# A change to a kernel

A Trainium2 kernel in raw Bass. Each change is traced through the code before it is run; then its result is given, and at the end why.

## The inputs

From the reference program:

~~~python
kernel_name = 'mk_flamingo_gated_d1_seqx_r4_d77ec5'
~~~

The reference program's inputs, by name, type and shape:

~~~text
x: float32 [4, 512, 512]
itok_BxS_13_99985: int32 [4, 512]
ctx_2048: float32 [4, 512, 512]
g_xattn: float32 [1]
g_ffn: float32 [1]
L0_ffn_w_gate: float32 [2048, 512]
L0_ffn_w_up: float32 [2048, 512]
L0_ffn_w_down: float32 [512, 2048]
~~~

## The kernel

This version passes the check below. Parts that the changes do not touch are left out, as marked.

~~~python
from contextlib import ExitStack
import concourse.bass as bass
from concourse import mybir
F32 = mybir.dt.float32
F32R = mybir.dt.float32r
BF16 = mybir.dt.bfloat16
I32 = mybir.dt.int32
ALU = mybir.AluOpType
ACT = mybir.ActivationFunctionType
AX_X = mybir.AxisListType.X
P = 128
T = 2048
D = 512
F = 2048
E = 4
NT = T // P
DC = D // P
FC = F // P
NQ = F // 512
VOCAB = 25000
PER_EXPERT = VOCAB // E
NI = NT + E - 1
N_LEAD = NT - 3
LN_EPS = 1e-5
Q_EPS = 1e-5
QB = 128.0
MAGIC = 12582912.0
HAD_SCALE = float(F) ** -0.5
C_ID, C_H, C_TRI, C_ONE, C_IOTA = 0, P, 2 * P, 3 * P, 4 * P
C_TOK, C_ROW = 5 * P, 5 * P + NT
C_PART, C_N = 5 * P + 2 * NT, 5 * P + 2 * NT + 4
def ds(i, n=1):
    return bass.ds(i, n)
class Steps:
    def __init__(self, eng, sem, base=0):
        self.eng, self.sem, self.base, self.n = eng, sem, base, 0
    def did(self, ins):
        ins.then_inc(self.sem, 1)
        self.n += 1
        return self.n
    def wait(self, number=None):
        self.eng.wait_ge(self.sem, self.base + (self.n if number is None else number))
def gated_moe_bitnet_kernel(nc, x, ids, ctxt, wgate, wup, wdown, gates, consts, out):
    with ExitStack() as persistent:
        def sb(name, shape, dt, stack=persistent):
            return stack.enter_context(nc.sbuf_tensor(name, shape, dt))
        def sem(name):
            return persistent.enter_context(nc.semaphore(name))
        cst = sb("cst", [P, C_N], F32)
        ident = cst[:, C_ID:C_ID + P]
        had = cst[:, C_H:C_H + P]
        ident_bf = sb("ident_bf", [P, P], BF16)
        xs = sb("xs", [P, NT, D], F32)
        wq = sb("wq", [P, 3, DC * F], BF16)
# ... lines 55 to 75 left out
        relu_top = sb("relu_top", [P, 1], F32)
        minus_127 = sb("minus_127", [P, P], BF16)
        down_sum = sb("down_sum", [P, D], BF16)
# ... lines 79 to 83 left out
        up_s = sb("up_s", [P, NT], F32)
# ... lines 85 to 133 left out
        mixed = sb("mixed", [P, 2, FC, P], F32, late)
        mT = sb("mT", [P, 2, 4, P], F32, late)
        y = sb("y", [P, 2, F], F32, late)
        yq = sb("yq", [P, 2, F], BF16, late)
        yqT = sb("yqT", [P, 2, 4, P], BF16, late)
# ... lines 139 to 141 left out
        yrec = sb("yrec", [P, 2], F32, late)
        yqs = sb("yqs", [P, 2], F32, late)
        out_s = sb("out_s", [P, NT], F32, late)
        res = sb("res", [P, 2, D], F32, late)
        late.close()
        bank = [persistent.enter_context(nc.psum_tensor(f"bank{b}", [P, 512], F32)) for b in range(8)]
        ps_xT, ps_h, ps_aT, ps_y, ps_rank, ps_order, ps_wsum = (bank[b] for b in (0, 1, 2, 3, 4, 5, 6))
        ps_gate, ps_up, ps_mT, ps_had, ps_yT, ps_down, ps_xqT = bank[0], (bank[1], bank[2]), *bank[3:8]
        yT_bf = ps_yT[:, :].bitcast(BF16).rearrange("p (b m) -> p b m", m=P)
        xqT_bf = ps_xqT[:, 0:D // 2].bitcast(BF16).rearrange("p (b m) -> p b m", m=P)
        in_small = sem("in_small")
        in_slot = [sem(f"in_slot{c}") for c in range(4)]
        gathered = [sem(f"gathered{t}") for t in range(4)]
# ... lines 155 to 165 left out
        wclip_set, wq_set = sem("wclip_set"), sem("wq_set")
# ... lines 167 to 169 left out
        down_sum_done, down_sum_set, top_set = sem("down_sum_done"), sem("down_sum_set"), sem("top_set")
        xqT_done, xqT_set = sem("xqT_done"), sem("xqT_set")
        gate_done, up_done, sg_set, prod_set = sem("gate_done"), sem("up_done"), sem("sg_set"), sem("prod_set")
        mixed_set, mT_done, mT_set = sem("mixed_set"), sem("mT_done"), sem("mT_set")
        had_done, y_set = sem("had_done"), sem("y_set")
        yqs_set, yround_set, yq_set = sem("yqs_set"), sem("yround_set"), sem("yq_set")
        yT_done, yqT_set, down_done, res_set = sem("yT_done"), sem("yqT_set"), sem("down_done"), sem("res_set")
        stored = [sem("stored0"), sem("stored1")]
        res_free = sem("res_free")
        block = persistent.enter_context(nc.Block())
        W_DRAM = (wgate, wup, wdown)
        @block.sync
        def _(sp):
            sp.dma_start(idt[:, :], ids).then_inc(in_small, 16)
            sp.dma_start(cst[:, :], consts).then_inc(in_small, 16)
            sp.dma_start(gate_in[:, :], gates).then_inc(in_small, 16)
            for e in range(E):
                sp.dma_start(stage[:, e, :], ctxt[:, e, :]).then_inc(in_slot[e], 16)
            for w in range(3):
                for c in range(4):
                    if w == 0:
                        sp.wait_ge(ct_lo_set, c + 1)
                    else:
                        sp.wait_ge(wq_set, 4 * (w - 1) + c + 1)
                    sp.dma_start(stage[:, c, :], W_DRAM[w][:, c, :]).then_inc(in_slot[c], 16)
# ... lines 195 to 201 left out
            def gather(t):
                pool.indirect_dma_start(out=xs[:, t, :], out_offset=None, in_=x,
                                        in_offset=bass.IndirectOffsetOnAxis(ap=order[:, t:t + 1], axis=0),
                                        bounds_check=T - 1).then_inc(gathered[min(t, 3)], 16)
            def item_scale(k, n):
                b = k % 2
                pool.wait_ge(stats_set, k + 1)
                nc.gpsimd.tensor_scalar(item_var[:, b:b + 1], item_mv[:, b, 1:2], 1.0, LN_EPS, ALU.mult,
                                        ALU.add).then_inc(pool_step, 1)
                pool.wait_ge(pool_step, n + 1)
                nc.gpsimd.tensor_tensor(item_rstd[:, b:b + 1], item_var[:, b:b + 1], neg_half[:, :],
                                        ALU.pow).then_inc(rstd_set, 1)
                return n + 1
# ... lines 215 to 223 left out
            def ffn_scale(t, n):
                b = t % 2
                pool.wait_ge(fstats_set, t + 1)
                nc.gpsimd.tensor_scalar(ffn_var[:, b:b + 1], ffn_mv[:, b, 1:2], 1.0, LN_EPS, ALU.mult,
                                        ALU.add).then_inc(pool_step, 1)
                pool.wait_ge(pool_step, n + 1)
                nc.gpsimd.tensor_tensor(ffn_rstd[:, b:b + 1], ffn_var[:, b:b + 1], neg_half[:, :],
                                        ALU.pow).then_inc(pool_step, 1)
                pool.wait_ge(pool_step, n + 2)
                nc.gpsimd.tensor_scalar(ffn_shift[:, b:b + 1], ffn_mv[:, b, 0:1], ffn_rstd[:, b:b + 1], -1.0,
                                        ALU.mult, ALU.mult).then_inc(frstd_set, 1)
                return n + 2
            def ffn_factors(t):
                b = t % 2
                pool.wait_ge(xamax_set, t + 1)
                if t >= 2:
                    pool.wait_ge(sg_set, NQ * (t - 1))
                nc.gpsimd.tensor_scalar(gate_s[:, b:b + 1], xamax[:, b:b + 1], gate_c[:, :], 1.0, ALU.mult, ALU.mult)
                nc.gpsimd.tensor_scalar(up_s[:, t:t + 1], xamax[:, b:b + 1], up_c[:, :], 1.0, ALU.mult,
                                        ALU.mult).then_inc(factors_set, 1)
# ... lines 244 to 263 left out
        def _(pe):
            def f32_transposes(bank_, src, done):
                for c in range(4):
                    last = nc.tensor.transpose(bank_[:, c * P:(c + 1) * P], src(c), ident)
                last.then_inc(done, 1)
# ... lines 269 to 280 left out
            def expert_of(k):
                return pe.value_load(exp_tab[0:1, ds(k)], min_val=0, max_val=E - 1)
            def product(bank_, lhs_hi, lhs_lo, e, done):
                last = None
                for c in range(DC):
                    cols = slice(c * P, (c + 1) * P)
                    for n, (l, r) in enumerate(((lhs_hi, ct_hi), (lhs_hi, ct_lo), (lhs_lo, ct_hi))):
                        last = nc.tensor.matmul(bank_[:, :], l[:, cols], r[:, ds(e * DC + c), :],
                                                start=(c == 0 and n == 0), stop=(c == DC - 1 and n == 2))
                last.then_inc(done, 1)
            def x_transposes(k, b):
                pe.wait_ge(xn_set, k + 1)
                f32_transposes(ps_xT, lambda c: xn[:, b, c * P:(c + 1) * P], xT_done)
            def up_product(k, b, first=False):
                e = expert_of(k)
                pe.wait_ge(xT_hi_set, k + 1)
                pe.wait_ge(xT_lo_set, k + 1)
                if not first:
                    pe.wait_ge(act_set, k)
                product(ps_h, xT_hi[:, :], xT_lo[:, :], e, h_done)
            def a_transposes(k):
                pe.wait_ge(act_set, k + 1)
                f32_transposes(ps_aT, lambda c: act[:, c * P:(c + 1) * P], aT_done)
            def down_product(k):
                e = expert_of(k)
                pe.wait_ge(aT_hi_set, k + 1)
                pe.wait_ge(aT_lo_set, k + 1)
                product(ps_y, aT_hi[:, :], aT_lo[:, :], e, y_done)
# ... lines 309 to 315 left out
            with pe.Fori(0, 3) as w:
                for i in range(6):
                    k = w * 6 + (i + 1)
                    up_product(k, (i + 1) % 2)
                    if i == 2:
                        pe.wait_ge(wabs_set, w * 4 + 4)
                        nc.tensor.matmul(ps_wsum[:, 0:4], cst[:, C_ONE:C_ONE + P],
                                         wabs[:, :], start=True, stop=True).then_inc(wsum_done, 1)
                    x_transposes(k + 1, i % 2)
                    down_product(k - 1)
                    a_transposes(k)
            down_product(NI - 1)
            def x_int_transposes(t, b):
                pe.wait_ge(xq_set, t + 1)
                for c in range(DC):
                    last = nc.tensor.transpose(xqT_bf[:, c, :], xq[:, b, c * P:(c + 1) * P], ident_bf[:, :])
                last.then_inc(xqT_done, 1)
            def body(t, b, gu=True, had_=True, down=True, down_last=True, xt=True):
                for n in range(NQ):
                    y_quarter = down if n >= 2 else down_last
                    m = (n - 2) % NQ
                    q_down = (t - 3) * NQ + (n - 2)
                    if had_:
                        if n % 2 == 0:
                            pe.wait_ge(mixed_set, (t - 2) * 2 + (n // 2 + 1))
                        f32_transposes(ps_mT, lambda c: mixed[:, b, 4 * n + c, :], mT_done)
                    if y_quarter:
                        pe.wait_ge(yq_set, q_down + 1)
                        for g in range(4):
                            block_ = m * 4 + g
                            last = nc.tensor.transpose(yT_bf[:, g, :],
                                                       yq[:, 1 - b if n >= 2 else b, block_ * P:(block_ + 1) * P],
                                                       ident_bf[:, :])
                        last.then_inc(yT_done, 1)
                    if gu:
                        if n == 0:
                            pe.wait_ge(xqT_set, t + 1)
                        q = t * NQ + n
                        if not (isinstance(q, int) and q == 0):
                            pe.wait_ge(sg_set, q)
                        for c in range(DC):
                            last = nc.tensor.matmul(ps_gate[:, :], xqT[:, b, c, :],
                                                    wq[:, 0, c * F + 512 * n:c * F + 512 * (n + 1)],
                                                    start=(c == 0), stop=(c == DC - 1))
                        last.then_inc(gate_done, 1)
                        if not (isinstance(q, int) and q < 2):
                            pe.wait_ge(prod_set, q - 1)
                        for c in range(DC):
                            last = nc.tensor.matmul(ps_up[n % 2][:, :], xqT[:, b, c, :],
                                                    wq[:, 1, c * F + 512 * n:c * F + 512 * (n + 1)],
                                                    start=(c == 0), stop=(c == DC - 1))
                        last.then_inc(up_done, 1)
                    if xt and n == 3:
                        x_int_transposes(t + 1, 1 - b)
                    if had_:
                        q = (t - 2) * NQ + n
                        pe.wait_ge(mT_set, q + 1)
                        if not (isinstance(q, int) and q == 0):
                            pe.wait_ge(y_set, q)
                        for c in range(4):
                            last = nc.tensor.matmul(ps_had[:, c * P:(c + 1) * P], mT[:, n % 2, c, :], had,
                                                    start=True, stop=True)
                        last.then_inc(had_done, 1)
                    if y_quarter:
                        pe.wait_ge(yqT_set, q_down + 1)
                        if m == 0:
                            if not (isinstance(t, int) and t == 3):
                                pe.wait_ge(res_set, t - 3)
                            nc.tensor.matmul(ps_down[:, :], minus_127[:, :], down_sum[:, :], start=True, stop=False)
                        for g in range(4):
                            block_ = m * 4 + g
                            last = nc.tensor.matmul(ps_down[:, :], yqT[:, m % 2, g, :],
                                                    wq[:, 2, block_ * D:(block_ + 1) * D],
                                                    start=False, stop=(m == 3 and g == 3))
                        last.then_inc(down_done, 1)
            pe.wait_ge(id_bf_set, 1)
            x_int_transposes(0, 0)
            pe.wait_ge(wq_set, 12)
            for t in range(4):
                body(t, t % 2, had_=t >= 2, down=t >= 3, down_last=False)
                if t == 0:
                    for g in range(FC):
                        last = nc.tensor.matmul(ps_down[:, :], ident_bf[:, :], wq[:, 2, g * D:(g + 1) * D],
                                                start=(g == 0), stop=(g == FC - 1))
                    last.then_inc(down_sum_done, 1)
                    pe.wait_ge(down_sum_set, 1)
                    pe.wait_ge(top_set, 1)
            with pe.Fori(2, NT // 2 - 1) as pair:
                for b in range(2):
                    t = pair * 2
                    body(t + b, b)
            for t in range(NT - 2, NT + 4):
                body(t, t % 2, gu=t < NT, had_=t < NT + 2, down=t < NT + 3, xt=t < NT - 1)
        @block.scalar
        def _(act_e):
            act_e.wait_ge(in_small, 48)
            nc.scalar.activation(tanh_g[:, :], gate_in[:, :], ACT.Tanh).then_inc(tanh_done, 1)
            nc.scalar.activation(item_var[:, :], gate_in[:, :], ACT.Silu).then_inc(act_step, 1)
            for e in range(E):
                act_e.wait_ge(in_slot[e], 16)
                nc.scalar.activation(ct_hi[:, e * DC:(e + 1) * DC, :].rearrange("p c n -> p (c n)"), stage[:, e, :],
                                     ACT.Copy).then_inc(ct_hi_set, 1)
            def x_upper(k, b):
                act_e.wait_ge(xT_done, k + 1)
                nc.scalar.activation(xT_hi[:, :], ps_xT[:, :], ACT.Copy).then_inc(xT_hi_set, 1)
            def silu_h(k, first=False):
                act_e.wait_ge(h_done, k + 1)
                nc.scalar.activation(sil, ps_h[:, :], ACT.Silu).then_inc(sil_set, 1)
            def a_upper(k):
                act_e.wait_ge(aT_done, k + 1)
                nc.scalar.activation(aT_hi[:, :], ps_aT[:, :], ACT.Copy).then_inc(aT_hi_set, 1)
            def weight_abs(w, c):
                act_e.wait_ge(in_slot[c], w * 16 + 32)
                nc.scalar.activation(wq[:, 2, c * F:(c + 1) * F], stage[:, c, :], ACT.Abs,
                                     accum_out=wabs[:, c:c + 1]).then_inc(wabs_set, 1)
            def weight_round(w, c):
                act_e.wait_ge(wclip_set, w * 4 + (c + 1))
                act_e.wait_ge(ct_hi_set, E)
                nc.scalar.activation(wq[:, ds(w), c * F:(c + 1) * F].rearrange("p a n -> p (a n)"), stage[:, c, :], ACT.Copy,
                                     bias=-MAGIC).then_inc(wq_set, 1)
# ... lines 436 to 452 left out
            def x_int_evacuate(t, b):
                act_e.wait_ge(xqT_done, t + 1)
                nc.scalar.activation(xqT[:, b, :, :], xqT_bf[:, :, :], ACT.Copy).then_inc(xqT_set, 1)
            def to_integers(quarter, b):
                nc.scalar.activation(quarter, quarter, ACT.Copy, bias=MAGIC,
                                     scale=yqs[:, b:b + 1]).then_inc(yround_set, 1)
            def body(t, b, gu=True, had_=True, rnd=True, rnd_last=True, down=True, down_last=True, xt=True):
                for n in range(NQ):
                    if had_:
                        q = (t - 2) * NQ + n
                        act_e.wait_ge(mT_done, q + 1)
                        if not (isinstance(q, int) and q < 2):
                            act_e.wait_ge(had_done, q - 1)
                        nc.scalar.activation(mT[:, n % 2, :, :].rearrange("p c m -> p (c m)"), ps_mT[:, :],
                                             ACT.Copy).then_inc(mT_set, 1)
                    if down if n >= 2 else down_last:
                        q = (t - 3) * NQ + (n - 2)
                        act_e.wait_ge(yT_done, q + 1)
                        if not (isinstance(q, int) and q < 2):
                            act_e.wait_ge(down_done, q - 1)
                        nc.scalar.activation(yqT[:, n % 2, :, :], yT_bf[:, :4, :], ACT.Copy).then_inc(yqT_set, 1)
                    rounding = rnd if n >= 1 else rnd_last
                    m, o = (n - 1) % NQ, 1 - b if n >= 1 else b
                    quarter = y[:, o, 512 * m:512 * (m + 1)]
                    if rounding and n != 1:
                        to_integers(quarter, o)
                    if gu:
                        q = t * NQ + n
                        act_e.wait_ge(gate_done, q + 1)
                        if not (isinstance(q, int) and q < 2):
                            act_e.wait_ge(prod_set, q - 1)
                        if n == 0:
                            act_e.wait_ge(factors_set, t + 1)
                        nc.scalar.activation(sg[:, n % 2, :], ps_gate[:, :], ACT.Silu,
                                             scale=gate_s[:, b:b + 1]).then_inc(sg_set, 1)
                    if rounding and n == 1:
                        act_e.wait_ge(yqs_set, t - 3 + 1)
                        to_integers(quarter, o)
                    if rounding:
                        act_e.wait_ge(yround_set, (t - 3) * NQ + (n - 1) + 1)
                        nc.scalar.activation(yq[:, o, 512 * m:512 * (m + 1)], quarter, ACT.Relu, scale=-1.0,
                                             bias=relu_top[:, :]).then_inc(yq_set, 1)
                    if xt and n == 0:
                        ln_normalise(t + 1, 1 - b)
                    if xt and n == 2:
                        ln_round(t + 1, 1 - b)
                    if xt and n == 3:
                        x_int_evacuate(t + 1, 1 - b)
                    if had_:
                        q = (t - 2) * NQ + n
                        act_e.wait_ge(had_done, q + 1)
                        nc.scalar.activation(y[:, b, 512 * n:512 * (n + 1)], ps_had[:, :], ACT.Copy).then_inc(y_set, 1)
            def ln_normalise(t, b):
                act_e.wait_ge(frstd_set, t + 1)
                act_e.wait_ge(ct_hi_set, E)
                nc.scalar.activation(xn2[:, b, :], xs[:, ds(t), :].rearrange("p a n -> p (a n)"), ACT.Identity,
                                     scale=ffn_rstd[:, b:b + 1], bias=ffn_shift[:, b:b + 1]).then_inc(xn2_set, 1)
            def ln_round(t, b):
                act_e.wait_ge(xqs_set, t + 1)
                nc.scalar.activation(xn2[:, b, :], xn2[:, b, :], ACT.Copy, bias=MAGIC,
                                     scale=xqs[:, b:b + 1]).then_inc(xround_set, 1)
            ln_normalise(0, 0)
            ln_round(0, 0)
            x_int_evacuate(0, 0)
            act_e.wait_ge(top_set, 1)
            for t in range(4):
                body(t, t % 2, had_=t >= 2, rnd=t >= 3, rnd_last=False, down=t >= 3, down_last=False)
                if t == 0:
                    act_e.wait_ge(down_sum_done, 1)
                    nc.scalar.activation(down_sum[:, :], ps_down[:, :], ACT.Copy).then_inc(down_sum_set, 1)
            with act_e.Fori(2, NT // 2 - 1) as pair:
                for b in range(2):
                    t = pair * 2
                    body(t + b, b)
            for t in range(NT - 2, NT + 4):
                body(t, t % 2, gu=t < NT, had_=t < NT + 2, rnd=t < NT + 3, down=t < NT + 3, xt=t < NT - 1)
        @block.vector
        def _(dve):
            tt, ts, stt = nc.vector.tensor_tensor, nc.vector.tensor_scalar, nc.vector.scalar_tensor_tensor
            st = Steps(dve, dve_step)
            dve.wait_ge(in_small, 48)
            for e in range(1, E):
                st.did(ts(member[:, e, :], idt[:, :], float(PER_EXPERT * e), None, ALU.is_ge))
            nc.vector.tensor_copy(ident_bf[:, :], ident).then_inc(id_bf_set, 1)
            st.did(nc.vector.memset(incl[:, :], 1.0))
            st.wait()
# ... lines 539 to 542 left out
            def ct_lower(e):
                dve.wait_ge(ct_hi_set, e + 1)
                hi = ct_hi[:, e * DC:(e + 1) * DC, :].rearrange("p c n -> p (c n)")
                lo = ct_lo[:, e * DC:(e + 1) * DC, :].rearrange("p c n -> p (c n)")
                tt(lo, stage[:, e, :], hi.bitcast(F32), ALU.subtract).then_inc(ct_lo_set, 1)
# ... lines 548 to 617 left out
            L, X = N_LEAD, N_LEAD + E - 1
# ... lines 619 to 630 left out
            def tile_of(k):
                return dve.value_load(tile_tab[0:1, ds(k)], min_val=0, max_val=NT - 1)
            def rows(tau):
                return xs[:, ds(tau), :].rearrange("p a n -> p (a n)")
            def stats(k, b, s):
                tau = tile_of(k)
                s.did(nc.vector.bn_stats(item_stats[:, b, :], rows(tau)))
                s.wait()
                nc.vector.memset(spacer[:, :], 0.0)
                nc.vector.bn_aggr(item_mv[:, b, :], item_stats[:, b, :]).then_inc(stats_set, 1)
            def normalise(k, b):
                tau = tile_of(k)
                dve.wait_ge(rstd_set, k + 1)
                dve.wait_ge(stats_set, k + 1)
                ts(xn[:, b, :], rows(tau), item_mv[:, b, 0:1], item_rstd[:, b:b + 1], ALU.subtract,
                   ALU.mult).then_inc(xn_set, 1)
            def x_lower(k, b):
                dve.wait_ge(xT_hi_set, k + 1)
                tt(xT_lo[:, :], ps_xT[:, :], xT_hi[:, :].bitcast(F32), ALU.subtract).then_inc(xT_lo_set, 1)
            def act_mul(k):
                dve.wait_ge(sil_set, k + 1)
                tt(act, ps_h[:, :], sil, ALU.mult).then_inc(act_set, 1)
            def a_lower(k):
                dve.wait_ge(aT_hi_set, k + 1)
                tt(aT_lo[:, :], ps_aT[:, :], aT_hi[:, :].bitcast(F32), ALU.subtract).then_inc(aT_lo_set, 1)
            def update(k):
                tau = tile_of(k)
                dve.wait_ge(y_done, k + 1)
                stt(rows(tau), ps_y[:, :], weight[:, ds(k)], rows(tau), ALU.mult, ALU.add).then_inc(item_done, 1)
# ... lines 660 to 682 left out
                    def clip_above(c):
                        s.did(ts(stage[:, c, :], stage[:, c, :], wscale[:, ds(w)], 1.0, ALU.mult, ALU.min))
# ... lines 685 to 717 left out
            def ln_stats(t, b, s):
                s.did(nc.vector.bn_stats(ffn_stats[:, b, :], rows(t)))
            def ln_aggregate(t, b, s):
                s.wait()
                nc.vector.memset(spacer[:, :], 0.0)
                nc.vector.bn_aggr(ffn_mv[:, b, :], ffn_stats[:, b, :]).then_inc(fstats_set, 1)
            def ln_max(t, b, s):
                dve.wait_ge(xn2_set, t + 1)
                return s.did(nc.vector.tensor_reduce(xmax[:, b:b + 1], xn2[:, b, :], AX_X, ALU.max,
                                                     apply_absolute_value=True))
            def ln_clip(b, s, max_step):
                s.wait(max_step)
                ts(xamax[:, b:b + 1], xmax[:, b:b + 1], Q_EPS, None, ALU.max).then_inc(xamax_set, 1)
            def ln_reciprocal(t, b, s):
                dve.wait_ge(xamax_set, t + 1)
                return s.did(nc.vector.reciprocal(xrec[:, b:b + 1], xamax[:, b:b + 1]))
            def ln_scale(b, s, reciprocal_step):
                s.wait(reciprocal_step)
                ts(xqs[:, b:b + 1], xrec[:, b:b + 1], QB, None, ALU.mult).then_inc(xqs_set, 1)
            def ln_quantise(t, b):
                dve.wait_ge(xround_set, t + 1)
                ts(xq[:, b, :], xn2[:, b, :], MAGIC, QB - 1, ALU.subtract, ALU.min).then_inc(xq_set, 1)
            def y_max(t, b, n, s):
                dve.wait_ge(y_set, t * NQ + (n + 1))
                return s.did(nc.vector.tensor_reduce(ymax_part[:, b, n:n + 1], y[:, b, 512 * n:512 * (n + 1)], AX_X, ALU.max,
                                              apply_absolute_value=True))
            def y_max_all(b, s, part_step):
                s.wait(part_step)
                return s.did(nc.vector.tensor_reduce(ymax[:, b:b + 1], ymax_part[:, b, :], AX_X, ALU.max))
            def y_clip(t, b, s, max_step):
                dve.wait_ge(factors_set, t + 1)
                s.wait(max_step)
                return s.did(ts(yamax[:, b:b + 1], ymax[:, b:b + 1], up_s[:, ds(t)], Q_EPS, ALU.mult, ALU.max))
            def y_reciprocal(t, b, s, clip_step):
                s.wait(clip_step)
                s.did(ts(out_s[:, ds(t)], yamax[:, b:b + 1], down_c[:, :], None, ALU.mult))
                return s.did(nc.vector.reciprocal(yrec[:, b:b + 1], yamax[:, b:b + 1]))
            def y_scale(t, b, s, reciprocal_step):
                s.wait(reciprocal_step)
                ts(yqs[:, b:b + 1], yrec[:, b:b + 1], up_s[:, ds(t)], QB, ALU.mult, ALU.mult).then_inc(yqs_set, 1)
            def multiply(t, b, n):
                dve.wait_ge(sg_set, t * NQ + (n + 1))
                dve.wait_ge(up_done, t * NQ + (n + 1))
                tt(prod[:, b, 4 * n:4 * n + 4, :].rearrange("p c m -> p (c m)"), ps_up[n % 2][:, :],
                   sg[:, n % 2, :], ALU.mult).then_inc(prod_set, 1)
            def butterfly(b, n, half):
                src = (prod[:, b, :, :], bfly[:, :, :], prod[:, b, :, :], bfly[:, :, :])[n]
                dst = (bfly[:, :, :], prod[:, b, :, :], bfly[:, :, :], mixed[:, b, :, :])[n]
                src, dst = (a.rearrange("p (g two h) m -> p g two (h m)", two=2, h=2 ** n) for a in (src, dst))
                return tt(dst[:, :, half], src[:, :, 0], src[:, :, 1], ALU.subtract if half else ALU.add)
            def finish(t, b):
                dve.wait_ge(down_done, t * NQ + NQ)
                dve.wait_ge(res_free, t + 1)
                stt(res[:, b, :], ps_down[:, :], out_s[:, ds(t)], rows(t), ALU.mult, ALU.add).then_inc(res_set, 1)
            def body(t, b, s, gu=True, bf=True, ym=True, rnd=True, fin=True, ln=True, ln2=True):
                o = 1 - b
                for n in range(NQ):
                    if ln and n == 2:
                        reciprocal_step = ln_reciprocal(t + 1, o, s)
                    if rnd and n == 0:
                        y_step = y_max(t - 3, o, 3, s)
                    if bf:
                        if n == 0:
                            dve.wait_ge(prod_set, (t - 1) * NQ + NQ)
                        else:
                            s.wait(bfly_step)
                        if n == 3:
                            if not (isinstance(t, int) and t < 3):
                                dve.wait_ge(mT_done, (t - 3) * NQ + NQ)
                            butterfly(o, n, 0).then_inc(mixed_set, 1)
                        else:
                            s.did(butterfly(o, n, 0))
                    if rnd and n == 1:
                        y_step = y_reciprocal(t - 3, o, s, y_step)
                    if ln and n == 3:
                        ln_quantise(t + 1, o)
                    if fin and n == 2:
                        finish(t - 4, b)
                    if ln and n == 2:
                        ln_scale(o, s, reciprocal_step)
                    if bf:
                        if n == 3:
                            butterfly(o, n, 1).then_inc(mixed_set, 1)
                        else:
                            bfly_step = s.did(butterfly(o, n, 1))
                    if rnd and n == 0:
                        y_step = y_max_all(o, s, y_step)
                    if rnd and n == 1:
                        y_scale(t - 3, o, s, y_step)
                    if ln and n == 1:
                        max_step = ln_max(t + 1, o, s)
                    if ln2 and n == 3:
                        ln_stats(t + 2, b, s)
                    if ym and n >= 1:
                        y_max(t - 2, b, n - 1, s)
                    if gu:
                        multiply(t, b, n)
                    if ln and n == 1:
                        ln_clip(o, s, max_step)
                    if ln2 and n == 3:
                        ln_aggregate(t + 2, b, s)
                    if rnd and n == 0:
                        y_step = y_clip(t - 3, o, s, y_step)
            def flags(t):
                return dict(gu=t < NT, bf=1 <= t <= NT, ym=2 <= t < NT + 2, rnd=3 <= t < NT + 3, fin=4 <= t,
                            ln=t < NT - 1, ln2=t < NT - 2)
            ln_stats(0, 0, st)
            ln_aggregate(0, 0, st)
# ... lines 826 to 841 left out
                    body(t + b, b, s)
                    assert s.n == per, s.n
            st.n += (NT - 6) * per
            for t in range(NT - 2, NT + 4):
                body(t, t % 2, st, **flags(t))
def constants():
    import numpy as np
    h = np.ones((1, 1), np.float32)
    while len(h) < P:
        h = np.block([[h, h], [h, -h]])
    c = np.zeros((P, C_N), np.float32)
    c[:, C_ID:C_ID + P] = np.eye(P)
    c[:, C_H:C_H + P] = h
    c[:, C_TRI:C_TRI + P] = np.triu(np.ones((P, P)), 1)
    c[:, C_ONE:C_ONE + P] = 1.0
    c[:, C_IOTA:C_IOTA + P] = np.arange(P)
    c[:, C_TOK:C_TOK + NT] = P * np.arange(NT) + np.arange(P)[:, None]
    c[:, C_ROW:C_ROW + NT] = P * np.arange(NT)
    c[:, C_PART] = np.arange(P)
    return c
def kernel(x, itok_BxS_13_99985, ctx_2048, g_xattn, g_ffn, L0_ffn_w_gate, L0_ffn_w_up, L0_ffn_w_down):
# ... lines 863 to 865 left out
    def rows_in_chunks(a, parts):
        return a.reshape(parts, P, -1).transpose(1, 0, 2)
# ... lines 868 to 870 left out
    arrays = {
# ... lines 872 to 877 left out
        "gates_dram": np.tile(np.concatenate([np.asarray(g_xattn), np.asarray(g_ffn)]), (P, 1)),
# ... lines 879 to 882 left out
    aps = [nc.dram_tensor(n, a.shape, mybir.dt.from_np(a.dtype), kind="ExternalInput").ap()
           for n, a in arrays.items()]
    out = nc.dram_tensor("out_dram", (T, D), F32, kind="ExternalOutput").ap()
# ... lines 886 to 889 left out
~~~

## The check

Each version is built for the chip and then run in the instruction-level simulator with its race detector on. The run must end, and the outputs must be finite and agree with the reference within bounds. A version can fail by a data race, a semaphore race, a deadlock, NaN or inf, wrong values, a read of memory that it has not written, or a refusal by the build. The simulator fills memory that was never written with NaN and refuses most reads of bytes that still belong to an earlier tile.

## Change 1, to the kernel above

~~~diff
--- before.py
+++ after.py
@@ -147,8 +147,8 @@
         bank = [persistent.enter_context(nc.psum_tensor(f"bank{b}", [P, 512], F32)) for b in range(8)]
         ps_xT, ps_h, ps_aT, ps_y, ps_rank, ps_order, ps_wsum = (bank[b] for b in (0, 1, 2, 3, 4, 5, 6))
         ps_gate, ps_up, ps_mT, ps_had, ps_yT, ps_down, ps_xqT = bank[0], (bank[1], bank[2]), *bank[3:8]
-        yT_bf = ps_yT[:, :].bitcast(BF16).rearrange("p (b m) -> p b m", m=P)
-        xqT_bf = ps_xqT[:, 0:D // 2].bitcast(BF16).rearrange("p (b m) -> p b m", m=P)
+        yT_bf, xqT_bf = (b_[:, 0:D // 2].bitcast(BF16).rearrange("p (b m) -> p b m", m=P) for b_ in (ps_yT, ps_xqT))
+        end_mT, end_had, end_yT, end_down = (ps_mT, ps_gate), (ps_had, ps_up[0]), (yT_bf, xqT_bf), (ps_down, ps_up[1])
         in_small = sem("in_small")
         in_slot = [sem(f"in_slot{c}") for c in range(4)]
         gathered = [sem(f"gathered{t}") for t in range(4)]
@@ -172,7 +172,8 @@
         gate_done, up_done, sg_set, prod_set = sem("gate_done"), sem("up_done"), sem("sg_set"), sem("prod_set")
         mixed_set, mT_done, mT_set = sem("mixed_set"), sem("mT_done"), sem("mT_set")
         had_done, y_set = sem("had_done"), sem("y_set")
-        yqs_set, yround_set, yq_set = sem("yqs_set"), sem("yround_set"), sem("yq_set")
+        yqs_set, yround_set, yq_set, yq_end_set = map(
+            sem, ("yqs_set", "yround_set", "yq_set", "yq_end_set"))
         yT_done, yqT_set, down_done, res_set = sem("yT_done"), sem("yqT_set"), sem("down_done"), sem("res_set")
         stored = [sem("stored0"), sem("stored1")]
         res_free = sem("res_free")
@@ -330,23 +331,41 @@
                 for c in range(DC):
                     last = nc.tensor.transpose(xqT_bf[:, c, :], xq[:, b, c * P:(c + 1) * P], ident_bf[:, :])
                 last.then_inc(xqT_done, 1)
+            def mix_transposes(t, b, n, bank_):
+                if n % 2 == 0:
+                    pe.wait_ge(mixed_set, t * 2 + (n // 2 + 1))
+                f32_transposes(bank_, lambda c: mixed[:, b, 4 * n + c, :], mT_done)
+            def hadamard(t, n, bank_):
+                pe.wait_ge(mT_set, t * NQ + n + 1)
+                for c in range(4):
+                    last = nc.tensor.matmul(bank_[:, c * P:(c + 1) * P], mT[:, n % 2, c, :], had, start=True, stop=True)
+                last.then_inc(had_done, 1)
+            def y_transposes(t, b, m, bank_, end=False):
+                if end:
+                    pe.wait_ge(yq_end_set, (t - (NT - 2)) * NQ + (m + 1))
+                else:
+                    pe.wait_ge(yq_set, t * NQ + (m + 1))
+                for g in range(4):
+                    block_ = m * 4 + g
+                    last = nc.tensor.transpose(bank_[:, g, :], yq[:, b, block_ * P:(block_ + 1) * P], ident_bf[:, :])
+                last.then_inc(yT_done, 1)
+            def down_product_int(t, m, bank_):
+                pe.wait_ge(yqT_set, t * NQ + (m + 1))
+                if m == 0:
+                    nc.tensor.matmul(bank_[:, :], minus_127[:, :], down_sum[:, :], start=True, stop=False)
+                for g in range(4):
+                    block_ = m * 4 + g
+                    last = nc.tensor.matmul(bank_[:, :], yqT[:, m % 2, g, :], wq[:, 2, block_ * D:(block_ + 1) * D],
+                                            start=False, stop=(m == 3 and g == 3))
+                last.then_inc(down_done, 1)
             def body(t, b, gu=True, had_=True, down=True, down_last=True, xt=True):
                 for n in range(NQ):
-                    y_quarter = down if n >= 2 else down_last
+                    y_quarter, t_down, b_down = (down, t - 3, 1 - b) if n >= 2 else (down_last, t - 4, b)
                     m = (n - 2) % NQ
-                    q_down = (t - 3) * NQ + (n - 2)
                     if had_:
-                        if n % 2 == 0:
-                            pe.wait_ge(mixed_set, (t - 2) * 2 + (n // 2 + 1))
-                        f32_transposes(ps_mT, lambda c: mixed[:, b, 4 * n + c, :], mT_done)
+                        mix_transposes(t - 2, b, n, ps_mT)
                     if y_quarter:
-                        pe.wait_ge(yq_set, q_down + 1)
-                        for g in range(4):
-                            block_ = m * 4 + g
-                            last = nc.tensor.transpose(yT_bf[:, g, :],
-                                                       yq[:, 1 - b if n >= 2 else b, block_ * P:(block_ + 1) * P],
-                                                       ident_bf[:, :])
-                        last.then_inc(yT_done, 1)
+                        y_transposes(t_down, b_down, m, yT_bf)
                     if gu:
                         if n == 0:
                             pe.wait_ge(xqT_set, t + 1)
@@ -369,43 +388,55 @@
                         x_int_transposes(t + 1, 1 - b)
                     if had_:
                         q = (t - 2) * NQ + n
-                        pe.wait_ge(mT_set, q + 1)
                         if not (isinstance(q, int) and q == 0):
                             pe.wait_ge(y_set, q)
-                        for c in range(4):
-                            last = nc.tensor.matmul(ps_had[:, c * P:(c + 1) * P], mT[:, n % 2, c, :], had,
-                                                    start=True, stop=True)
-                        last.then_inc(had_done, 1)
+                        hadamard(t - 2, n, ps_had)
                     if y_quarter:
-                        pe.wait_ge(yqT_set, q_down + 1)
-                        if m == 0:
-                            if not (isinstance(t, int) and t == 3):
-                                pe.wait_ge(res_set, t - 3)
-                            nc.tensor.matmul(ps_down[:, :], minus_127[:, :], down_sum[:, :], start=True, stop=False)
-                        for g in range(4):
-                            block_ = m * 4 + g
-                            last = nc.tensor.matmul(ps_down[:, :], yqT[:, m % 2, g, :],
-                                                    wq[:, 2, block_ * D:(block_ + 1) * D],
-                                                    start=False, stop=(m == 3 and g == 3))
-                        last.then_inc(down_done, 1)
+                        if m == 0 and not (isinstance(t, int) and t == 3):
+                            pe.wait_ge(res_set, t - 3)
+                        down_product_int(t_down, m, ps_down)
+            def tail():
+                A, B, C = NT - 3, NT - 2, NT - 1
+                for m in (2, 3):
+                    y_transposes(A, A % 2, m, yT_bf)
+                    down_product_int(A, m, ps_down)
+                mix_transposes(C, C % 2, 0, end_mT[0])
+                for n in range(NQ):
+                    if n + 1 < NQ:
+                        if n >= 1:
+                            pe.wait_ge(mT_set, C * NQ + n)
+                        mix_transposes(C, C % 2, n + 1, end_mT[(n + 1) % 2])
+                    pe.wait_ge(y_set, C * NQ + n - 1)
+                    hadamard(C, n, end_had[n % 2])
+                pe.wait_ge(res_set, A + 1)
+                quarters = [(t, m) for t in (B, C) for m in range(NQ)]
+                for i, (t, m) in enumerate(quarters):
+                    if i == 0:
+                        y_transposes(t, t % 2, m, end_yT[0], end=True)
+                    if i + 1 < len(quarters):
+                        t_next, m_next = quarters[i + 1]
+                        if i >= 1:
+                            pe.wait_ge(yqT_set, B * NQ + i)
+                        y_transposes(t_next, t_next % 2, m_next, end_yT[(i + 1) % 2], end=True)
+                    down_product_int(t, m, end_down[t - B])
             pe.wait_ge(id_bf_set, 1)
+            pe.wait_ge(wq_set, 12)
+            for g in range(FC):
+                last = nc.tensor.matmul(ps_down[:, :], ident_bf[:, :], wq[:, 2, g * D:(g + 1) * D],
+                                        start=(g == 0), stop=(g == FC - 1))
+            last.then_inc(down_sum_done, 1)
             x_int_transposes(0, 0)
-            pe.wait_ge(wq_set, 12)
+            pe.wait_ge(down_sum_set, 1)
+            pe.wait_ge(top_set, 1)
             for t in range(4):
                 body(t, t % 2, had_=t >= 2, down=t >= 3, down_last=False)
-                if t == 0:
-                    for g in range(FC):
-                        last = nc.tensor.matmul(ps_down[:, :], ident_bf[:, :], wq[:, 2, g * D:(g + 1) * D],
-                                                start=(g == 0), stop=(g == FC - 1))
-                    last.then_inc(down_sum_done, 1)
-                    pe.wait_ge(down_sum_set, 1)
-                    pe.wait_ge(top_set, 1)
             with pe.Fori(2, NT // 2 - 1) as pair:
                 for b in range(2):
                     t = pair * 2
                     body(t + b, b)
-            for t in range(NT - 2, NT + 4):
-                body(t, t % 2, gu=t < NT, had_=t < NT + 2, down=t < NT + 3, xt=t < NT - 1)
+            for t in range(NT - 2, NT + 1):
+                body(t, t % 2, gu=t < NT, xt=t < NT - 1)
+            tail()
         @block.scalar
         def _(act_e):
             act_e.wait_ge(in_small, 48)
@@ -453,29 +484,40 @@
             def x_int_evacuate(t, b):
                 act_e.wait_ge(xqT_done, t + 1)
                 nc.scalar.activation(xqT[:, b, :, :], xqT_bf[:, :, :], ACT.Copy).then_inc(xqT_set, 1)
-            def to_integers(quarter, b):
+            def y_round(b, m):
+                quarter = y[:, b, 512 * m:512 * (m + 1)]
                 nc.scalar.activation(quarter, quarter, ACT.Copy, bias=MAGIC,
                                      scale=yqs[:, b:b + 1]).then_inc(yround_set, 1)
+            def mT_evacuate(t, n, bank_):
+                q = t * NQ + n
+                act_e.wait_ge(mT_done, q + 1)
+                if not (isinstance(q, int) and q < 2):
+                    act_e.wait_ge(had_done, q - 1)
+                nc.scalar.activation(mT[:, n % 2, :, :].rearrange("p c m -> p (c m)"), bank_[:, :],
+                                     ACT.Copy).then_inc(mT_set, 1)
+            def yqT_evacuate(t, m, bank_):
+                q = t * NQ + m
+                act_e.wait_ge(yT_done, q + 1)
+                if not (isinstance(q, int) and q < 2):
+                    act_e.wait_ge(down_done, q - 1)
+                nc.scalar.activation(yqT[:, m % 2, :, :], bank_[:, :, :], ACT.Copy).then_inc(yqT_set, 1)
+            def y_evacuate(t, b, n, bank_):
+                act_e.wait_ge(had_done, t * NQ + n + 1)
+                nc.scalar.activation(y[:, b, 512 * n:512 * (n + 1)], bank_[:, :], ACT.Copy).then_inc(y_set, 1)
+            def y_cut(t, b, m):
+                act_e.wait_ge(yround_set, t * NQ + m + 1)
+                nc.scalar.activation(yq[:, b, 512 * m:512 * (m + 1)], y[:, b, 512 * m:512 * (m + 1)], ACT.Relu,
+                                     scale=-1.0, bias=relu_top[:, :]).then_inc(yq_set, 1)
             def body(t, b, gu=True, had_=True, rnd=True, rnd_last=True, down=True, down_last=True, xt=True):
                 for n in range(NQ):
+                    rounding, t_rnd, b_rnd = (rnd, t - 3, 1 - b) if n >= 1 else (rnd_last, t - 4, b)
+                    m = (n - 1) % NQ
                     if had_:
-                        q = (t - 2) * NQ + n
-                        act_e.wait_ge(mT_done, q + 1)
-                        if not (isinstance(q, int) and q < 2):
-                            act_e.wait_ge(had_done, q - 1)
-                        nc.scalar.activation(mT[:, n % 2, :, :].rearrange("p c m -> p (c m)"), ps_mT[:, :],
-                                             ACT.Copy).then_inc(mT_set, 1)
+                        mT_evacuate(t - 2, n, ps_mT)
                     if down if n >= 2 else down_last:
-                        q = (t - 3) * NQ + (n - 2)
-                        act_e.wait_ge(yT_done, q + 1)
-                        if not (isinstance(q, int) and q < 2):
-                            act_e.wait_ge(down_done, q - 1)
-                        nc.scalar.activation(yqT[:, n % 2, :, :], yT_bf[:, :4, :], ACT.Copy).then_inc(yqT_set, 1)
-                    rounding = rnd if n >= 1 else rnd_last
-                    m, o = (n - 1) % NQ, 1 - b if n >= 1 else b
-                    quarter = y[:, o, 512 * m:512 * (m + 1)]
+                        yqT_evacuate(t - 3 if n >= 2 else t - 4, (n - 2) % NQ, yT_bf)
                     if rounding and n != 1:
-                        to_integers(quarter, o)
+                        y_round(b_rnd, m)
                     if gu:
                         q = t * NQ + n
                         act_e.wait_ge(gate_done, q + 1)
@@ -486,12 +528,10 @@
                         nc.scalar.activation(sg[:, n % 2, :], ps_gate[:, :], ACT.Silu,
                                              scale=gate_s[:, b:b + 1]).then_inc(sg_set, 1)
                     if rounding and n == 1:
-                        act_e.wait_ge(yqs_set, t - 3 + 1)
-                        to_integers(quarter, o)
+                        act_e.wait_ge(yqs_set, t_rnd + 1)
+                        y_round(b_rnd, m)
                     if rounding:
-                        act_e.wait_ge(yround_set, (t - 3) * NQ + (n - 1) + 1)
-                        nc.scalar.activation(yq[:, o, 512 * m:512 * (m + 1)], quarter, ACT.Relu, scale=-1.0,
-                                             bias=relu_top[:, :]).then_inc(yq_set, 1)
+                        y_cut(t_rnd, b_rnd, m)
                     if xt and n == 0:
                         ln_normalise(t + 1, 1 - b)
                     if xt and n == 2:
@@ -499,9 +539,21 @@
                     if xt and n == 3:
                         x_int_evacuate(t + 1, 1 - b)
                     if had_:
-                        q = (t - 2) * NQ + n
-                        act_e.wait_ge(had_done, q + 1)
-                        nc.scalar.activation(y[:, b, 512 * n:512 * (n + 1)], ps_had[:, :], ACT.Copy).then_inc(y_set, 1)
+                        y_evacuate(t - 2, b, n, ps_had)
+            def tail():
+                A, B, C = NT - 3, NT - 2, NT - 1
+                y_round(A % 2, 3)
+                yqT_evacuate(A, 2, yT_bf)
+                y_cut(A, A % 2, 3)
+                yqT_evacuate(A, 3, yT_bf)
+                mT_evacuate(C, 0, end_mT[0])
+                for n in range(NQ):
+                    if n + 1 < NQ:
+                        mT_evacuate(C, n + 1, end_mT[(n + 1) % 2])
+                    y_evacuate(C, C % 2, n, end_had[n % 2])
+                for t in (B, C):
+                    for m in range(NQ):
+                        yqT_evacuate(t, m, end_yT[m % 2])
             def ln_normalise(t, b):
                 act_e.wait_ge(frstd_set, t + 1)
                 act_e.wait_ge(ct_hi_set, E)
@@ -512,20 +564,20 @@
                 nc.scalar.activation(xn2[:, b, :], xn2[:, b, :], ACT.Copy, bias=MAGIC,
                                      scale=xqs[:, b:b + 1]).then_inc(xround_set, 1)
             ln_normalise(0, 0)
+            act_e.wait_ge(down_sum_done, 1)
+            nc.scalar.activation(down_sum[:, :], ps_down[:, :], ACT.Copy).then_inc(down_sum_set, 1)
             ln_round(0, 0)
             x_int_evacuate(0, 0)
             act_e.wait_ge(top_set, 1)
             for t in range(4):
                 body(t, t % 2, had_=t >= 2, rnd=t >= 3, rnd_last=False, down=t >= 3, down_last=False)
-                if t == 0:
-                    act_e.wait_ge(down_sum_done, 1)
-                    nc.scalar.activation(down_sum[:, :], ps_down[:, :], ACT.Copy).then_inc(down_sum_set, 1)
             with act_e.Fori(2, NT // 2 - 1) as pair:
                 for b in range(2):
                     t = pair * 2
                     body(t + b, b)
-            for t in range(NT - 2, NT + 4):
-                body(t, t % 2, gu=t < NT, had_=t < NT + 2, rnd=t < NT + 3, down=t < NT + 3, xt=t < NT - 1)
+            for t in range(NT - 2, NT + 1):
+                body(t, t % 2, gu=t < NT, xt=t < NT - 1)
+            tail()
         @block.vector
         def _(dve):
             tt, ts, stt = nc.vector.tensor_tensor, nc.vector.tensor_scalar, nc.vector.scalar_tensor_tensor
@@ -752,9 +804,10 @@
                 s.wait(clip_step)
                 s.did(ts(out_s[:, ds(t)], yamax[:, b:b + 1], down_c[:, :], None, ALU.mult))
                 return s.did(nc.vector.reciprocal(yrec[:, b:b + 1], yamax[:, b:b + 1]))
-            def y_scale(t, b, s, reciprocal_step):
+            def y_scale(t, b, s, reciprocal_step, sign=1):
                 s.wait(reciprocal_step)
-                ts(yqs[:, b:b + 1], yrec[:, b:b + 1], up_s[:, ds(t)], QB, ALU.mult, ALU.mult).then_inc(yqs_set, 1)
+                ts(yqs[:, b:b + 1], yrec[:, b:b + 1], up_s[:, ds(t)], sign * QB, ALU.mult,
+                   ALU.mult).then_inc(yqs_set, 1)
             def multiply(t, b, n):
                 dve.wait_ge(sg_set, t * NQ + (n + 1))
                 dve.wait_ge(up_done, t * NQ + (n + 1))
@@ -765,16 +818,16 @@
                 dst = (bfly[:, :, :], prod[:, b, :, :], bfly[:, :, :], mixed[:, b, :, :])[n]
                 src, dst = (a.rearrange("p (g two h) m -> p g two (h m)", two=2, h=2 ** n) for a in (src, dst))
                 return tt(dst[:, :, half], src[:, :, 0], src[:, :, 1], ALU.subtract if half else ALU.add)
-            def finish(t, b):
+            def finish(t, b, bank_=ps_down):
                 dve.wait_ge(down_done, t * NQ + NQ)
                 dve.wait_ge(res_free, t + 1)
-                stt(res[:, b, :], ps_down[:, :], out_s[:, ds(t)], rows(t), ALU.mult, ALU.add).then_inc(res_set, 1)
+                stt(res[:, b, :], bank_[:, :], out_s[:, ds(t)], rows(t), ALU.mult, ALU.add).then_inc(res_set, 1)
             def body(t, b, s, gu=True, bf=True, ym=True, rnd=True, fin=True, ln=True, ln2=True):
                 o = 1 - b
                 for n in range(NQ):
                     if ln and n == 2:
                         reciprocal_step = ln_reciprocal(t + 1, o, s)
-                    if rnd and n == 0:
+                    if rnd and n == 0 and gu:
                         y_step = y_max(t - 3, o, 3, s)
                     if bf:
                         if n == 0:
@@ -787,6 +840,8 @@
                             butterfly(o, n, 0).then_inc(mixed_set, 1)
                         else:
                             s.did(butterfly(o, n, 0))
+                    if rnd and n == 0 and not gu:
+                        y_step = y_max(t - 3, o, 3, s)
                     if rnd and n == 1:
                         y_step = y_reciprocal(t - 3, o, s, y_step)
                     if ln and n == 3:
@@ -818,8 +873,31 @@
                         ln_aggregate(t + 2, b, s)
                     if rnd and n == 0:
                         y_step = y_clip(t - 3, o, s, y_step)
+            def y_integers(t, b, m):
+                quarter = y[:, b, 512 * m:512 * (m + 1)]
+                st.did(ts(quarter, quarter, yqs[:, b:b + 1], MAGIC, ALU.mult, ALU.add))
+                st.wait()
+                ts(yq[:, b, 512 * m:512 * (m + 1)], quarter, MAGIC - (QB - 1), 0.0, ALU.subtract,
+                   ALU.max).then_inc(yq_end_set, 1)
+            def tail():
+                A, B, C = NT - 3, NT - 2, NT - 1
+                for t in (B, C):
+                    for n in range(NQ):
+                        step = y_max(t, t % 2, n, st)
+                    step = y_max_all(t % 2, st, step)
+                    step = y_clip(t, t % 2, st, step)
+                    step = y_reciprocal(t, t % 2, st, step)
+                    y_scale(t, t % 2, st, step, sign=-1)
+                    dve.wait_ge(yqs_set, t + 1)
+                    for m in range(NQ):
+                        y_integers(t, t % 2, m)
+                        if t == B and m == 0:
+                            finish(A, A % 2, end_down[0])
+                        if t == C and m == 1:
+                            finish(B, B % 2, end_down[0])
+                finish(C, C % 2, end_down[1])
             def flags(t):
-                return dict(gu=t < NT, bf=1 <= t <= NT, ym=2 <= t < NT + 2, rnd=3 <= t < NT + 3, fin=4 <= t,
+                return dict(gu=t < NT, bf=1 <= t <= NT, ym=2 <= t < NT, rnd=3 <= t, fin=4 <= t,
                             ln=t < NT - 1, ln2=t < NT - 2)
             ln_stats(0, 0, st)
             ln_aggregate(0, 0, st)
@@ -842,8 +920,9 @@
                     body(t + b, b, s)
                     assert s.n == per, s.n
             st.n += (NT - 6) * per
-            for t in range(NT - 2, NT + 4):
+            for t in range(NT - 2, NT + 1):
                 body(t, t % 2, st, **flags(t))
+            tail()
 def constants():
     import numpy as np
     h = np.ones((1, 1), np.float32)
~~~

### Trace

1. The diff, in order.
- PSUM names: `yT_bf` becomes 4 blocks. `end_mT` = banks 3, 0; `end_had` = banks 4, 1; `end_yT` = banks 5, 7; `end_down` = banks 6, 2.
- One new semaphore, `yq_end_set`.
- PE: helpers are factored out and `tail()` added. The `down_sum` product moves ahead of `x_int_transposes(0, 0)`. The last bodies run t = 14..16.
- ACT: helpers and `tail()` added; the `down_sum` copy moves between `ln_normalise(0,0)` and `ln_round(0,0)`.
- DVE: `y_scale` gains a sign and `finish` a bank. `y_max(t-3, o, 3)` moves when `gu` is false. `y_integers` and `tail()` are added and the flags change.

2. Do the factored helpers keep the body's counts? PE with n<2 uses t_down = t-4, m = n+2, so it waits `yq_set` for (t-4)*4+n+3. The old value was (t-3)*4+n-2+1, which is the same. ACT `y_cut` at n=0 gives (t-4)*4+4 = (t-3)*4, as before. `yqT[:, m % 2]` equals `n % 2`. `res_set` is now awaited before `yqT_set`, but both stood before the same matmuls. The counts are equal.

3. Start-up: PE writes bank 6 after `pe.wait_ge(wq_set, 12)`. Bank 6 is also `ps_wsum`. The increments to 12 come from `weight_round`, which waits `wclip_set`; the clip uses `wscale`. The lines deriving it from bank 6 are left out, but the clip of w=2 needs the w=2 sum. `wq[:, 2]` is complete at 12.

4. Can start-up deadlock? ACT waits `down_sum_done` after `ln_normalise(0,0)`. PE needs `id_bf_set`, `wq_set` 12 and its own earlier work. The rounds producing 12 must precede ACT's body, and none is printed after the helper definitions, so they precede `ln_normalise`. `ln_round` follows the copy, DVE then sets `xq_set`, and PE's `x_int_transposes(0,0)` follows its product. `top_set` was already required by ACT before body 0, hence it cannot depend on that body's ACT work. Bank 6 is next written at t=3, after `down_sum_set`. No cycle appears.

5. State at the end of t=16. PE: had tiles 0..14, down through tile 13 m=1. ACT: y_set 60, rounding through tile 13 m=2 (yq_set 55). DVE: mixed_set 32, finish(12), yqs_set 14. The tails start with A=13 m=2,3. ACT runs round(13,3), yqT(13,2), cut(13,3), yqT(13,3). PE needs yq_set 55, then yqT_set 55, yq_set 56, yqT_set 56. All are met in that order.

6. Reuse of bank 0 by `mix_transposes(C, 1, 1, end_mT[1])`: the last reader is the Silu at q=63 (sg_set 64). PE waited mixed_set 31. DVE reached that increment after `multiply`, which waited sg_set 64. Banks 1 and 2 were last read by multiply q=62, 63; DVE waited prod_set 64 before tile 15's butterfly. Bank 7 was last read by the evacuation of tile 15, and PE waited xqT_set 16. All four are ordered.

7. Tail transposes. n=1 waits `mT_set` 61 (evacuation of C,0) before rewriting bank 3. n=2 waits 62 before bank 0. ACT `mT_evacuate(C,n)` waits mT_done 61+n and had_done 59+n, which frees the `mT` half read two products back. ACT evacuates n+1 before y(n), and PE transposes n+1 before hadamard n, so the orders agree.

8. `pe.wait_ge(y_set, C * NQ + n - 1)` gives 59, 60, 61, 62. For n=2 bank 4's reader is y(C,0), y_set 61, and for n=3 bank 1's is y(C,1), 62: correct. For n=0 bank 4's last reader is `y_evacuate(14, 3)`, which makes y_set 60, and the wait is 59. Is hadamard(C,0) a bank conflict?

9. `hadamard` also waits `mT_set` 61, incremented on completion of ACT's `mT_evacuate(C, 0)`, issued after y_evacuate(14,3) and four other tail instructions. PE had also waited yqT_set 56. The Trainium skill's PSUM page calls the ScalarE queue strict FIFO, and updates on an engine instruction fire at completion, so the earlier read has ended. The older body leans on such ordering too: DVE overwrites `yqs` for tile t-3 without any wait on `yround_set`, only on later ACT increments. The short count does not open a race.

10. Tail quarters. `yT_done`, `yqT_set` and `down_done` continue at 57. Before quarter i+1 PE waits yqT_set 56+i, the evacuation of quarter i-1 from the same bank. Parity i%2 equals ACT's `m % 2`, since B starts at i=0 and C at i=4. `yqT_evacuate` waits down_done q-1, freeing its half. Bank 6 is restarted for B after `res_set` 14, set by finish(A). C accumulates in bank 2, with start on its first matmul.

11. DVE tail dependencies: y_max(14) waits y_set 57..60. yqs_set 15 follows y_scale. yq[0] previously held tile 12; finish(12) waited down_done 52, past its transposes. yq[1] held 13; finish(A) waited 56. Overwriting yqs[1] for C follows y_set 64, after ACT's last `y_round`. y[1] is refilled by ACT only after yqs_set 14, past DVE's maxima for tile 13. These are all closed.

12. Tail deadlock? finish(A) needs down_done 56, which needs nothing from DVE's tail. C's hadamards need mixed_set 32, already set. finish(B), after y_integers(C,1), needs down_done 60. Before down(B,3) PE transposes (C,0), needing yq_end_set 5, which DVE has given. finish(C) needs 64 after yq_end_set 8. The order is consistent. `res_free`'s producer is left out; its threshold t+1 is unchanged.

13. Values: yqs is negative, so quarter = MAGIC - r. Subtracting MAGIC-127 gives 127-r, clamped at 0, matching Relu(relu_top - quarter) as the `minus_127` correction expects. Values up to 255 fit bf16 exactly. Round-to-even is symmetric; two roundings instead of one move at most rare ties. `st.wait()` separates the two DVE operations, and `dve.wait_ge(yqs_set, t + 1)` covers the scalar.

14. Moved y_max at t=16: the step numbers are captured by return value, and the loop's `per` is untouched because `gu` is true there. For tile 14 the maxima n=0..3 are all in the tail, because `ym` stops at t<16. y_max(13, 0..2) ran at t=15 and n=3 at t=16. Nothing is skipped.

15. Forecast: no fault found. The riskiest access is hadamard(C,0) on bank 4 with a y_set wait one short, closed by `pe.wait_ge(mT_set, t * NQ + n + 1)` = 61 from a later ACT instruction. A pass is expected.

Verdict before the run: it passes the check (chance of passing: 86 in 100).

### Result

The version passed the check.

## Why change 1 passed

A near version failed with a semaphore race:

~~~text
SemaphoreRace: DVE (I-4738) increments semaphore 164:yq_set from 56 to 57 and is not ordered after PE (I-2534)'s wait for it >= 56, which can be met by Activation (I-3362) (incremented it to 56) and also by this update: on hardware the wait may pass after either.
~~~

From that version to this one (the hunks that bear on the fault; 2 others are left out):

~~~diff
--- before.py
+++ after.py
@@ -173,5 +173,6 @@
         mixed_set, mT_done, mT_set = sem("mixed_set"), sem("mT_done"), sem("mT_set")
         had_done, y_set = sem("had_done"), sem("y_set")
-        yqs_set, yround_set, yq_set = sem("yqs_set"), sem("yround_set"), sem("yq_set")
+        yqs_set, yround_set, yq_set, yq_end_set = map(
+            sem, ("yqs_set", "yround_set", "yq_set", "yq_end_set"))
         yT_done, yqT_set, down_done, res_set = sem("yT_done"), sem("yqT_set"), sem("down_done"), sem("res_set")
         stored = [sem("stored0"), sem("stored1")]
@@ -340,6 +341,9 @@
                     last = nc.tensor.matmul(bank_[:, c * P:(c + 1) * P], mT[:, n % 2, c, :], had, start=True, stop=True)
                 last.then_inc(had_done, 1)
-            def y_transposes(t, b, m, bank_):
-                pe.wait_ge(yq_set, t * NQ + (m + 1))
+            def y_transposes(t, b, m, bank_, end=False):
+                if end:
+                    pe.wait_ge(yq_end_set, (t - (NT - 2)) * NQ + (m + 1))
+                else:
+                    pe.wait_ge(yq_set, t * NQ + (m + 1))
                 for g in range(4):
                     block_ = m * 4 + g
@@ -409,10 +413,10 @@
                 for i, (t, m) in enumerate(quarters):
                     if i == 0:
-                        y_transposes(t, t % 2, m, end_yT[0])
+                        y_transposes(t, t % 2, m, end_yT[0], end=True)
                     if i + 1 < len(quarters):
                         t_next, m_next = quarters[i + 1]
                         if i >= 1:
                             pe.wait_ge(yqT_set, B * NQ + i)
-                        y_transposes(t_next, t_next % 2, m_next, end_yT[(i + 1) % 2])
+                        y_transposes(t_next, t_next % 2, m_next, end_yT[(i + 1) % 2], end=True)
                     down_product_int(t, m, end_down[t - B])
             pe.wait_ge(id_bf_set, 1)
@@ -873,5 +879,5 @@
                 st.wait()
                 ts(yq[:, b, 512 * m:512 * (m + 1)], quarter, MAGIC - (QB - 1), 0.0, ALU.subtract,
-                   ALU.max).then_inc(yq_set, 1)
+                   ALU.max).then_inc(yq_end_set, 1)
             def tail():
                 A, B, C = NT - 3, NT - 2, NT - 1
@@ -879,6 +885,4 @@
                     for n in range(NQ):
                         step = y_max(t, t % 2, n, st)
-                    if t == C:
-                        finish(B, B % 2, end_down[0])
                     step = y_max_all(t % 2, st, step)
                     step = y_clip(t, t % 2, st, step)
@@ -890,4 +894,6 @@
                         if t == B and m == 0:
                             finish(A, A % 2, end_down[0])
+                        if t == C and m == 1:
+                            finish(B, B % 2, end_down[0])
                 finish(C, C % 2, end_down[1])
             def flags(t):
~~~

The easiest place to break was the handover of rounding from ACT to DVE. For tiles 0 to 13 ACT's `y_cut` increments `yq_set`, ending at 14·4 = 56. For tiles 14 and 15 DVE's `y_integers` writes `yq`.

The near version let DVE increment `yq_set` too. PE waits for 56 before it transposes the last quarter of tile 13. DVE's first `y_integers` needs `y_set` 60, which ACT gives before its last `y_cut`. It waits for nothing after PE's wait, since `finish(A, ...)` comes later. So DVE's increment could stand in for ACT's, and PE could read that quarter too early. The message shows the rule: an increment that could also meet a wait must be ordered after that wait or after the increments that the wait counted, and this one is ordered after neither.

Here `.then_inc(yq_end_set, 1)` keeps DVE's counts 1 to 8 apart. PE waits on them with `(t - (NT - 2)) * NQ + (m + 1)`, and only ACT increments `yq_set`.

By the code, the near version also held a cycle, not run. `finish(B, ...)` stood before C's integers. It needs `down_done` 60, but PE transposes C's quarter 0 before B's last product. Moving it to `if t == C and m == 1` breaks that cycle.

On a chip. No chip run of this version is shown, and a pass in the simulator leaves that open.

The trace in hindsight. The forecast was right, but its reasons were incomplete. Step 12 closed the deadlock with the correct counts: `yq_end_set` 5 comes before the wait for `down_done` 60. No step asked why the tail has its own semaphore or who else could meet PE's wait for `yq_set` 56. Step 5 counted that wait, and step 11 checked only the reuse of `yq`. Step 15 named the bank 4 wait of 59 as riskiest. Step 9's `mT_set` 61 does order it, and the pass agrees for the simulator. Steps 3 and 4 rested on left-out lines for the weight sum, the clip and `top_set`, and step 13 on the unprinted value of `relu_top`. The pass settles these only for the check.

To carry over. When a tail moves a producer to another engine, check whether its increments can meet waits meant for the old producer. Also check that a result it awaits does not need work queued behind it on the same engine.
